# Second layer norm of the closing phase: row moments by accumulating Vector and Scalar instructions instead of bn_stats/bn_aggr, with pipeline lags re-spaced

A Trainium2 kernel in raw Bass, reviewed for correctness before it was run.

## The reference

~~~python
import numpy as np
import jax
import jax.numpy as jnp
def _softmax(x, axis=-1):
    return jax.nn.softmax(x, axis=axis)
def _gelu(x):
    return jax.nn.gelu(x, approximate=True)
def _silu(x):
    return jax.nn.silu(x)
def _sigmoid(x):
    return jax.nn.sigmoid(x)
def _layernorm(x, axis=-1, eps=1e-05):
    m = jnp.mean(x, axis=axis, keepdims=True)
    v = jnp.var(x, axis=axis, keepdims=True)
    return (x - m) / jnp.sqrt(v + eps)
def _scatter_add(tgt, idx, src, axis=0):
    return tgt.at[idx].add(src)
def _segment_sum(src, seg, n):
    return jax.ops.segment_sum(src, seg, n)
kernel_name = 'mk_seq_preln_d1_jaxref_r4_46ddff'
def setup_inputs(seed: int=0):
    np.random.seed(seed)
    _w = jnp.asarray
    def _L0_attn_setup():
        import jax, jax.numpy as jnp
        import numpy as np
        B, L, D, H = (1, 512, 256, 16)
        d = D // H
        def _forward(x, Wqkv_w, Wqkv_b, out_w, out_b, W_static, Lambda_raw, Gamma, gate_w1, gate_b1, gate_w2, gate_b2):
            Bb, Ll, Dm = x.shape
            Hh = Gamma.shape[0]
            dd = Dm // Hh
            scale = 1.0 / np.sqrt(dd)
            qkv = (x @ Wqkv_w + Wqkv_b).reshape(Bb, Ll, 3, Hh, dd)
            q = jnp.transpose(qkv[:, :, 0], (0, 2, 1, 3))
            k = jnp.transpose(qkv[:, :, 1], (0, 2, 1, 3))
            v = jnp.transpose(qkv[:, :, 2], (0, 2, 1, 3))
            scores = jnp.einsum('bhid,bhjd->bhij', q, k) * scale
            causal_mask = jnp.triu(jnp.full((Ll, Ll), -10000.0, dtype=scores.dtype), 1)
            attn = jax.nn.softmax(scores + causal_mask, axis=-1)
            y_softmax = jnp.einsum('bhij,bhjd->bhid', attn, v)
            retention = 1.0 - jax.nn.sigmoid(Lambda_raw)
            k_stp = k * scale
            def step(state, inp):
                q_t, k_t, v_t = inp
                hebbian = v_t[..., :, None] * k_t[..., None, :]
                state = retention * state + Gamma * hebbian
                y_t = jnp.einsum('bhij,bhj->bhi', W_static + state, q_t)
                return (state, y_t)
            state0 = jnp.zeros((Bb, Hh, dd, dd), x.dtype)
            qT = jnp.moveaxis(q, 2, 0)
            kT = jnp.moveaxis(k_stp, 2, 0)
            vT = jnp.moveaxis(v, 2, 0)
            _, ys = jax.lax.scan(step, state0, (qT, kT, vT))
            y_stp = jnp.moveaxis(ys, 0, 2)
            g = jax.nn.gelu(x @ gate_w1 + gate_b1, approximate=False)
            alpha = jax.nn.sigmoid(g @ gate_w2 + gate_b2)
            alpha = jnp.transpose(alpha, (0, 2, 1))[..., None]
            y = alpha * y_softmax + (1.0 - alpha) * y_stp
            y = jnp.transpose(y, (0, 2, 1, 3)).reshape(Bb, Ll, Dm)
            return y @ out_w + out_b
        key = jax.random.key(seed)
        ks = jax.random.split(key, 8)
        s = 1.0 / np.sqrt(D)
        return {'x': jax.random.normal(ks[0], (B, L, D), jnp.float32), 'Wqkv_w': jax.random.normal(ks[1], (D, 3 * D), jnp.float32) * s, 'Wqkv_b': jnp.zeros((3 * D,), jnp.float32), 'out_w': jax.random.normal(ks[2], (D, D), jnp.float32) * s, 'out_b': jnp.zeros((D,), jnp.float32), 'W_static': jnp.zeros((H, d, d), jnp.float32), 'Lambda_raw': jax.random.uniform(ks[3], (H, d, d), jnp.float32, -3.0, 3.0), 'Gamma': jax.random.uniform(ks[4], (H, d, d), jnp.float32, -0.5 / np.sqrt(d), 0.5 / np.sqrt(d)), 'gate_w1': jax.random.normal(ks[5], (D, D // 2), jnp.float32) * s, 'gate_b1': jnp.zeros((D // 2,), jnp.float32), 'gate_w2': jax.random.normal(ks[6], (D // 2, H), jnp.float32) * (1.0 / np.sqrt(D // 2)), 'gate_b2': jnp.zeros((H,), jnp.float32)}
    _L0_attn_in = _L0_attn_setup()
    def _L0_ffn_setup():
        import jax, jax.numpy as jnp
        import numpy as np
        FP8_MAX = 448.0
        def quant_fp8(x):
            amax = jnp.max(jnp.abs(x)).astype(jnp.float32)
            scale = jnp.minimum(FP8_MAX / jnp.maximum(amax, 1e-12), FP8_MAX)
            x_fp8 = jnp.clip(x * scale, -FP8_MAX, FP8_MAX).astype(jnp.float8_e4m3fn)
            return (x_fp8, 1.0 / scale)
        key = jax.random.key(seed)
        k1, k2, k3 = jax.random.split(key, 3)
        B, S, IN, OUT = (4, 2048, 256, 256)
        input = jax.random.normal(k1, (B, S, IN), dtype=jnp.float32)
        bound = 1.0 / np.sqrt(IN)
        weight = jax.random.uniform(k2, (OUT, IN), dtype=jnp.float32, minval=-bound, maxval=bound)
        bias = jax.random.uniform(k3, (OUT,), dtype=jnp.float32, minval=-bound, maxval=bound)
        return {'input': input, 'weight': weight, 'bias': bias}
    _L0_ffn_in = _L0_ffn_setup()
    _d = {'L0_attn_x': _L0_attn_in['x'], 'L0_attn_Wqkv_w': _L0_attn_in['Wqkv_w'], 'L0_attn_Wqkv_b': _L0_attn_in['Wqkv_b'], 'L0_attn_out_w': _L0_attn_in['out_w'], 'L0_attn_out_b': _L0_attn_in['out_b'], 'L0_attn_W_static': _L0_attn_in['W_static'], 'L0_attn_Lambda_raw': _L0_attn_in['Lambda_raw'], 'L0_attn_Gamma': _L0_attn_in['Gamma'], 'L0_attn_gate_w1': _L0_attn_in['gate_w1'], 'L0_attn_gate_b1': _L0_attn_in['gate_b1'], 'L0_attn_gate_w2': _L0_attn_in['gate_w2'], 'L0_attn_gate_b2': _L0_attn_in['gate_b2'], 'L0_ffn_weight': _L0_ffn_in['weight'], 'L0_ffn_bias': _L0_ffn_in['bias']}
    _x0 = _d['L0_attn_x']
    _d['L0_attn_x'] = jax.random.normal(jax.random.fold_in(jax.random.key(seed), 1), (1, 4096, 256), dtype=_x0.dtype)
    del _x0
    return _d
def reference(L0_attn_x, L0_attn_Wqkv_w, L0_attn_Wqkv_b, L0_attn_out_w, L0_attn_out_b, L0_attn_W_static, L0_attn_Lambda_raw, L0_attn_Gamma, L0_attn_gate_w1, L0_attn_gate_b1, L0_attn_gate_w2, L0_attn_gate_b2, L0_ffn_weight, L0_ffn_bias):
    def _L0_attn_ref(x, Wqkv_w, Wqkv_b, out_w, out_b, W_static, Lambda_raw, Gamma, gate_w1, gate_b1, gate_w2, gate_b2):
        import jax, jax.numpy as jnp
        import numpy as np
        B, L, D, H = (1, 512, 256, 16)
        d = D // H
        def _forward(x, Wqkv_w, Wqkv_b, out_w, out_b, W_static, Lambda_raw, Gamma, gate_w1, gate_b1, gate_w2, gate_b2):
            Bb, Ll, Dm = x.shape
            Hh = Gamma.shape[0]
            dd = Dm // Hh
            scale = 1.0 / np.sqrt(dd)
            qkv = (x @ Wqkv_w + Wqkv_b).reshape(Bb, Ll, 3, Hh, dd)
            q = jnp.transpose(qkv[:, :, 0], (0, 2, 1, 3))
            k = jnp.transpose(qkv[:, :, 1], (0, 2, 1, 3))
            v = jnp.transpose(qkv[:, :, 2], (0, 2, 1, 3))
            scores = jnp.einsum('bhid,bhjd->bhij', q, k) * scale
            causal_mask = jnp.triu(jnp.full((Ll, Ll), -10000.0, dtype=scores.dtype), 1)
            attn = jax.nn.softmax(scores + causal_mask, axis=-1)
            y_softmax = jnp.einsum('bhij,bhjd->bhid', attn, v)
            retention = 1.0 - jax.nn.sigmoid(Lambda_raw)
            k_stp = k * scale
            def step(state, inp):
                q_t, k_t, v_t = inp
                hebbian = v_t[..., :, None] * k_t[..., None, :]
                state = retention * state + Gamma * hebbian
                y_t = jnp.einsum('bhij,bhj->bhi', W_static + state, q_t)
                return (state, y_t)
            state0 = jnp.zeros((Bb, Hh, dd, dd), x.dtype)
            qT = jnp.moveaxis(q, 2, 0)
            kT = jnp.moveaxis(k_stp, 2, 0)
            vT = jnp.moveaxis(v, 2, 0)
            _, ys = jax.lax.scan(step, state0, (qT, kT, vT))
            y_stp = jnp.moveaxis(ys, 0, 2)
            g = jax.nn.gelu(x @ gate_w1 + gate_b1, approximate=False)
            alpha = jax.nn.sigmoid(g @ gate_w2 + gate_b2)
            alpha = jnp.transpose(alpha, (0, 2, 1))[..., None]
            y = alpha * y_softmax + (1.0 - alpha) * y_stp
            y = jnp.transpose(y, (0, 2, 1, 3)).reshape(Bb, Ll, Dm)
            return y @ out_w + out_b
        return _forward(x, Wqkv_w, Wqkv_b, out_w, out_b, W_static, Lambda_raw, Gamma, gate_w1, gate_b1, gate_w2, gate_b2)
    def _L0_ffn_ref(input, weight, bias):
        import jax, jax.numpy as jnp
        import numpy as np
        FP8_MAX = 448.0
        def quant_fp8(x):
            amax = jnp.max(jnp.abs(x)).astype(jnp.float32)
            scale = jnp.minimum(FP8_MAX / jnp.maximum(amax, 1e-12), FP8_MAX)
            x_fp8 = jnp.clip(x * scale, -FP8_MAX, FP8_MAX).astype(jnp.float8_e4m3fn)
            return (x_fp8, 1.0 / scale)
        prev_shape = input.shape
        x2d = input.reshape(-1, weight.shape[1])
        w_fp8, w_scale = quant_fp8(weight)
        x_fp8, x_scale = quant_fp8(x2d)
        acc = jnp.matmul(x_fp8.astype(jnp.float32), w_fp8.astype(jnp.float32).T)
        out2d = (acc * (x_scale * w_scale) + bias).astype(jnp.bfloat16)
        out = out2d.reshape(*prev_shape[:-1], weight.shape[0]).astype(input.dtype)
        return out
    x = L0_attn_x
    x = x + _L0_attn_ref(_layernorm(x, axis=-1), L0_attn_Wqkv_w, L0_attn_Wqkv_b, L0_attn_out_w, L0_attn_out_b, L0_attn_W_static, L0_attn_Lambda_raw, L0_attn_Gamma, L0_attn_gate_w1, L0_attn_gate_b1, L0_attn_gate_w2, L0_attn_gate_b2)
    x = x + _L0_ffn_ref(_layernorm(x, axis=-1), L0_ffn_weight, L0_ffn_bias)
    return x
_drawn_inputs = setup_inputs
def setup_inputs(seed=0):
    import zlib
    import numpy as np
    out = dict(_drawn_inputs(seed))
    spreads = {'L0_attn_Wqkv_b': (0.0, 0.1),
     'L0_attn_out_b': (0.0, 0.1),
     'L0_attn_W_static': (0.0, 0.1),
     'L0_attn_gate_b1': (0.0, 0.653),
     'L0_attn_gate_b2': (0.0, 0.567)}
    factors = {}
    for name, (base, spread) in spreads.items():
        noise = np.random.default_rng([zlib.crc32(name.encode()), seed]).standard_normal(out[name].shape)
        drawn = base * np.exp(spread * noise) if base else spread * noise
        out[name] = jnp.asarray(drawn.astype(out[name].dtype))
    for name, factor in factors.items():
        out[name] = (out[name] * factor).astype(out[name].dtype)
    return out
~~~

## The kernel before

This version passed the check below.

Parts that the change does not touch are left out, as marked.

~~~python
from contextlib import ExitStack
import concourse.bass as bass
from concourse import mybir
F32 = mybir.dt.float32
BF16 = mybir.dt.bfloat16
F16 = mybir.dt.float16
I32 = mybir.dt.int32
ALU = mybir.AluOpType
ACT = mybir.ActivationFunctionType
AX = mybir.AxisListType
P = 128
T, D, H = 4096, 256, 16
HD = D // H
CH = 512
NCH = T // CH
TPC = CH // P
NT = T // P
GH = 4
NG = H // GH
HALF = 2
HPH = H // HALF
GATE = D // 2
VW = 32
VN = HD + 1
SPLIT_Q = (0, 0, 1)
SPLIT_K = (0, 1, 0)
KS = len(SPLIT_Q) * HD
KR = KS + 2
SIDES = 2
SIDE = P // SIDES
PAIRS = GH // SIDES
GAIN = 64.0
SHIFT_UNIT = 2.0 ** 15
X_GAIN = 2.0 ** 10
W_GAIN = 2.0 ** 13
SPLIT_PRODUCTS = ((0, 0), (0, 1), (1, 0))
SCALE = HD ** -0.5
SCORE_SCALE = SCALE / GAIN ** 2
MASKED = -10000.0 / SCORE_SCALE
EPS = 1e-5
# ... lines 41 to 43 left out
EXPONENT_BITS = 0x7F800000
ORDER = (3, 4, 5, 6, 7, 2, 1, 0)
FIRST = 5
FIRST_USERS = 3
LONG_END = 1 + max(s for s in range(NCH) if ORDER[s] >= FIRST)
KEY_TILES = tuple(TPC * (c + 1) for c in ORDER)
TILE_AT = tuple(sum(KEY_TILES[:s]) for s in range(NCH))
TILES = sum(KEY_TILES)
MAXES = tuple(GH * TPC * (c + 1) for c in ORDER)
MAX_AT = tuple(sum(MAXES[:s]) for s in range(NCH))
N_MAX = sum(MAXES)
ITEMS = [(s, n) for s in range(NCH) for n in range(MAXES[s])]
AHEAD = MAXES[0] + MAXES[1]
SHIFT_LEAD = 1
OUT_LEAD = 2
BLOCKS = CH // 4
PAIR = CH // 2
PLACES = 2
Q_PAD = CH + PLACES
UNITS = 64
SWEEP = 16
N_SWEEPS = UNITS // SWEEP
BATCH = 4
N_BATCHES = UNITS // BATCH
SWEEP_BATCHES = SWEEP // BATCH
BURST = 2 * BATCH
N_BURSTS = UNITS // BURST
SWEEP_BURSTS = SWEEP // BURST
STATES = 4
PERIOD = TILES // N_BATCHES
LAST_PERIOD = 8
SLOT_AT, V_AFTER, KQ_AFTER, LAG_AFTER = 4, 1, 1, 2
P_SLOTS = 3
V_LAG = 2
WHOLE = 2
S_BANKS = 3
M_BANKS = 4
O_BANK = S_BANKS + M_BANKS
O_SPARE, SPARE_FROM = S_BANKS, 5
PLAIN_TILE = "USSMMvSSMMw"
BURST_TILE = "USSMMRMMSSMMV"
SCAN_TILE = "USSRvSSMMw"
LAG_TILE = "USSMMVSSMMR"
ALL_BANKS = S_BANKS + M_BANKS
RING = 2 * BATCH
UNITS_PER_CHUNK = 7
STORES_PER_CHUNK = 16 * (3 + 2 + 1)
LOADS_PER_CHUNK = 16 * 2
N_SCALE = 6
N_WEIGHTS = 11
PAD = 1024
STACK_LOADS = SIDES * len(SPLIT_K)
SHIFTED = 16 * 2 * SIDES
FIRST_USE = {0: "first", 2: "long", 3: "rest"}
LOADS = {
# ... lines 99 to 111 left out
PAIRS_FIRST = MAXES[0] // SIDES
PAIRS_AT = {5: (2, 3, 4, 5), 6: (0, 1, 2, 3, 4, 5), 7: (0, 1, 2, 3, 4, 5)}
PROJ_BANK, FIRST_MAX_BANK, TAIL_MAX_BANK, ROWS_BANK = 2, 4, 0, 6
EARLY_PAIRS = {6: 1}
MAX_BANKS = (FIRST_MAX_BANK, TAIL_MAX_BANK)
EARLY = [name for name in LOADS if LOADS[name][2] < 0]
LATER = [name for name in LOADS if LOADS[name][2] >= 0]
# ... lines 119 to 127 left out
def recurrence_steps(last):
    period = LAST_PERIOD if last else PERIOD
    moves, slots = {}, {}
    def add(at, t, *step):
        at.setdefault(max(t, 0), []).append(step)
    for B in range(N_BATCHES):
# ... lines 134 to 279 left out
FIRST_STEPS = first_steps()
# ... lines 281 to 284 left out
FIRST_TURNS, TURNS = turn_numbers(FIRST_STEPS), [turn_numbers(steps) for steps in STEPS]
TURNS_AT = [len(FIRST_TURNS) + sum(len(TURNS[n]) for n in range(group)) for group in range(NG)]
TURN_CREDIT = 2 * NCH
FIRST_LAGS = 1
STEP_LAGS = N_SWEEPS
FIRST_EMPTIED = emptied_before(FIRST_STEPS, {})[0]
# ... lines 291 to 294 left out
def preln_attention_ffn_kernel(nc, x, wqkv, bqkv, out_w, out_b, w_static, lam, gamma, gate_w1,
                               gate_b1, gate_w2, gate_b2, ffn_wt, ffn_b, out):
    ctx = ExitStack()
    with ctx:
        def sb(name, shape, dt=F32, where=ctx):
            return where.enter_context(nc.sbuf_tensor(name, shape, dt))
        def sem(name):
            return ctx.enter_context(nc.semaphore(name))
        PS = ctx.enter_context(nc.psum_tensor("PS", [P, 8, CH], F32))
        qk_parts = nc.dram_tensor("qk_parts", [2, 2 * D, T], F16).ap()
        qkv_t = nc.dram_tensor("qkv_t", [3 * D, T], F32).ap()
        v_rows = nc.dram_tensor("v_rows", [NG, P, NT, GH * VN], F32).ap()
        y_soft = nc.dram_tensor("y_soft", [T, D], F32).ap()
        y_stp_t = nc.dram_tensor("y_stp_t", [HALF, P, PAD + T], F32).ap()
# ... lines 309 to 368 left out
        sums_made, scanned = free_sem("sums_made", 2), sem("scanned")
        carried, weighed = free_sem("carried", HALF * HD // BATCH), free_sem("weighed", 2 * BATCH)
        lag_products, lag_ready = sem("lag_products"), free_sem("lag_ready", 1)
        lag_emptied = free_sem("lag_emptied", STEP_LAGS)
        lag_weighted = free_sem("lag_weighted", 1)
        middle_scaled, middle_made = sem("middle_scaled"), free_sem("middle_made", 1)
        weights_peak = sem("weights_peak")
        gains_ready, weights_made = sem("gains_ready"), sem("weights_made")
        burst_done = free_sem("burst_done", 2)
        stp_stored = [free_sem(f"stp_stored{k}", 16) for k in range(2)]
        soft_loaded = [sem(f"soft_loaded{k}") for k in range(2)]
        x_again = [sem(f"x_again{k}") for k in range(2)]
        stp_turned, diff_made, diff_weighted = free_sem("stp_turned", 2), free_sem("diff_made", 2), sem("diff_weighted")
        xb_made, y_made, y_turned = free_sem("xb_made", 2), free_sem("y_made", 2), sem("y_turned")
        yt_evac, attn_ready, x1_made = free_sem("yt_evac", 2), free_sem("attn_ready", 2), free_sem("x1_made", 2)
        stats2, mv2, rstd2, nmr2 = sem("stats2"), sem("mv2"), sem("rstd2"), sem("nmr2")
        xn2_made, amax_made, amax_all = sem("xn2_made"), sem("amax_made"), sem("amax_all")
        scale_chain, peak_ready = sem("scale_chain"), sem("peak_ready")
        scaled_ahead, trial_made = sem("scaled_ahead"), sem("trial_made")
        scaled, exponent_done, magic_done = sem("scaled"), sem("exponent_done"), sem("magic_done")
        shifted, rounded, r_turned = sem("shifted"), free_sem("rounded", 2), free_sem("r_turned", 2)
        rt_evac, ffn_ready = free_sem("rt_evac", 2), free_sem("ffn_ready", 2)
        ffn_biased, ffn_turned, out_made = free_sem("ffn_biased", 2), free_sem("ffn_turned", 2), free_sem("out_made", 2)
        out_stored = [free_sem(f"out_stored{k}", 16) for k in range(2)]
        early = ctx.enter_context(ExitStack())
        Q_st = sb("Q_st", [P, NCH, PAIRS, CH], F16, where=early)
        K_first = sb("K_first", [P, PAIRS, FIRST * CH], F16, where=early)
        decay_x = sb("decay_x", [P, HALF * SWEEP_BATCHES, BATCH * (BLOCKS + 1)], where=early)
        sum_e = sb("sum_e", [P, HALF, HD, PLACES, VW], where=early)
        lag_sum = sb("lag_sum", [P, HALF, P], where=early)
        pmax = sb("pmax", [P, 2, GH * TPC, NCH], where=early)
        neg_max = sb("neg_max", [P, 2, GH * TPC], where=early)
        pro = ExitStack()
        with pro:
# ... lines 403 to 441 left out
            with nc.Block() as block:
# ... lines 443 to 514 left out
                def _(pool):
                    def power(c1):
                        pool.wait_ge(var_done, c1)
                        pool.tensor_tensor(rstd[:, :], var_eps[:, :], neg_half[:, :], ALU.pow).then_inc(rstd_done, 1)
                    def low_half(c):
                        pool.wait_ge(high_done, c + 1)
# ... lines 521 to 673 left out
                def _(act):
# ... lines 675 to 677 left out
                    for dst, src in [
# ... lines 679 to 687 left out
                        act.dma_start(dst, src).then_inc(weights_loaded, 16)
                    def columns(it, par):
                        for c in range(HALF):
                            act.wait_ge(xnt_ready, it * 4 + par * 2 + c + 5)
                            act.wait_ge(proj_ready, it * 14 + par * 7 + 7)
                            act.activation(xn_t[:, par, 0, c, :], PS[:, c, :], ACT.Identity, scale=X_GAIN).then_inc(xnt_high, 1)
                    def products(it, par):
                        act.wait_ge(stored[par], it * STORES_PER_CHUNK + STORES_PER_CHUNK)
                        for u in range(4):
                            act.wait_ge(proj_ready, it * 14 + par * 7 + u + 15)
                            act.activation(proj[:, par, u, :], PS[:, PROJ_BANK + u % 2, :], ACT.Identity,
                                           bias=chan_bias[:, u:u + 1], scale=chan_gain[:, u:u + 1]).then_inc(proj_evac, 1)
                        for u in range(4, 6):
                            act.wait_ge(proj_ready, it * 14 + par * 7 + u + 15)
                            act.activation(proj[:, par, u, :], PS[:, PROJ_BANK + u % 2, :], ACT.Identity,
                                           bias=bqkv_sb[:, u:u + 1], scale=w_unit[:, 3:4]).then_inc(proj_evac, 1)
                        act.wait_ge(proj_ready, it * 14 + par * 7 + 21)
                        act.wait_ge(z_ready, it * 2 + par + 1)
# ... lines 706 to 708 left out
                    def rows_and_logits(it, par):
                        for half in range(HALF):
                            act.wait_ge(vrow_ready, it * 4 + par * 2 + half + 1)
                            for n in range(HALF):
                                ins = act.activation(vaug[:, par, half * HALF + n, :, :, 0:HD],
                                                     PS[:, ROWS_BANK + half, :].rearrange("p (j g h d) -> p g j h d", j=TPC, g=HALF, h=GH)[:, n],
                                                     ACT.Identity)
                            ins.then_inc(vrow_evac, 1)
                        act.wait_ge(z_ready, it * 2 + par + 3)
                        act.activation(z[:, bass.ds(it * (2 * TPC) + par * TPC, TPC), :],
# ... lines 719 to 748 left out
                def _(dve):
                    def moments(it, par):
# ... lines 751 to 753 left out
                        for j in range(TPC):
                            ins = dve.bn_stats(stats[:, j, :], xin[:, par, j, :])
                        ins.then_inc(stats_done, 1)
                        dve.wait_ge(stats_done, c1)
                        dve.sem_inc(beats, 1)
                        for j in range(TPC):
                            ins = dve.bn_aggr(mv[:, j, :], stats[:, j, :])
                        ins.then_inc(mv_done, 1)
                        dve.wait_ge(mv_done, c1)
                        dve.tensor_scalar(var_eps[:, :], mv[:, :, 1], EPS, None, ALU.add).then_inc(var_done, 1)
                    def normalise(it, par):
                        dve.wait_ge(rstd_done, it * 2 + par + 1)
                        dve.wait_ge(xnt_ready, it * 4 + par * 2 + 2)
                        for j in range(TPC):
                            ins = dve.tensor_scalar(xn[:, par, j, :], xin[:, par, j, :], mv[:, j, 0:1],
                                                    rstd[:, j:j + 1], ALU.subtract, ALU.mult)
                        ins.then_inc(xn_ready, 1)
                    def split(it, par):
                        dve.wait_ge(proj_evac, it * 14 + par * 7 + 11)
# ... lines 773 to 796 left out
                    dve.wait_ge(peak_found, 3)
                    dve.tensor_scalar(w_unit[:, 0:1], w_unit[:, 2:3], 1e-30, None, ALU.max).then_inc(unit_ready, 1)
                    dve.wait_ge(unit_ready, 1)
                    dve.tensor_scalar(w_unit[:, 1:2].bitcast(I32), w_unit[:, 0:1].bitcast(I32), EXPONENT_BITS, None,
# ... lines 801 to 803 left out
                    dve.wait_ge(peak_found, 4)
                    dve.tensor_scalar(w_unit[:, 2:3], w_unit[:, 0:1], W_GAIN, None, ALU.mult).then_inc(unit_ready, 1)
                    dve.tensor_scalar(w_unit[:, 3:4], w_unit[:, 1:2], 1.0 / (W_GAIN * X_GAIN), None, ALU.mult)\
                        .then_inc(unit_ready, 1)
# ... lines 808 to 813 left out
                    dve.wait_ge(scales_ready, 3)
                    dve.tensor_scalar(bounds[:, :], bounds[:, :], 1e-30, None, ALU.max).then_inc(scales_ready, 1)
                    dve.wait_ge(scales_ready, 4)
                    dve.reciprocal(ratio[:, :], bounds[:, 0:HALF]).then_inc(scales_ready, 1)
# ... lines 818 to 823 left out
                    dve.wait_ge(bounds_ready, 4)
                    dve.tensor_scalar(chan_scale[:, 0:HALF], ratio[:, :], GAIN, None, ALU.mult).then_inc(bounds_ready, 1)
                    dve.reciprocal(chan_scale[:, HALF:4], ratio[:, :]).then_inc(bounds_ready, 1)
                    dve.wait_ge(bounds_ready, 6)
# ... lines 828 to 831 left out
                    dve.wait_ge(unit_ready, 4)
                    dve.tensor_scalar(chan_gain[:, :], chan_scale[:, :], w_unit[:, 3:4], None, ALU.mult).then_inc(scales_ready, 1)
                    low_columns(0, 0)
                    low_weights(w_parts[:, 1, :, 2 * D:3 * D], wqkv_sb[:, :, 2 * D:3 * D], w_parts[:, 0, :, 2 * D:3 * D], 2)
# ... lines 836 to 838 left out
                    n_setup = 1
                    def link(ins):
                        nonlocal n_setup
                        n_setup += 1
                        ins.then_inc(dve_setup, 1)
                        dve.wait_ge(dve_setup, n_setup)
                    def set_recurrence():
# ... lines 846 to 920 left out
        with att:
# ... lines 922 to 940 left out
            with nc.Block() as block:
# ... lines 942 to 1040 left out
                def _(pool):
                    def columns(B):
                        first = (B // SWEEP_BATCHES % HALF) * HD + B % SWEEP_BATCHES * BATCH
                        return slice(first, first + BATCH)
# ... lines 1045 to 1062 left out
                    def block_sums(g, B):
                        n1 = g * N_BATCHES + B + 1
                        own = sums[:, B % 2]
                        for k in range(0, BATCH, 2):
                            slot = BATCH * (B % 2) + k
                            pool.wait_ge(u_scaled, g * UNITS + BATCH * B + k + 2)
                            pool.tensor_tensor(pairs[:, B % 2, k:k + 2], pairs[:, B % 2, k:k + 2],
                                               v_exp[:, slot:slot + 2, 1:CH:2], ALU.add).then_inc(pair_made, 1)
                        pool.wait_ge(carried, n1)
                        pool.sem_inc(beats, 1)
                        pool.tensor_copy(own[:, :, 0], carry[:, columns(B)]).then_inc(sums_made, 1)
                        pool.wait_ge(pair_made, n1 * 2)
                        pool.sem_inc(beats, 1)
                        pool.tensor_tensor(own[:, :, 1:], pairs[:, B % 2, :, 0:PAIR:2],
                                           decay[:, 1, columns(B)].unsqueeze(2).broadcast_to([P, BATCH, BLOCKS]), ALU.mult)\
                            .then_inc(quad_scaled, 1)
                        pool.wait_ge(quad_scaled, n1)
                        pool.tensor_tensor(own[:, :, 1:], own[:, :, 1:], pairs[:, B % 2, :, 1:PAIR:2], ALU.add)\
                            .then_inc(sums_made, 1)
                    def weigh(g, B):
                        n1 = g * N_BATCHES + B + 1
                        own = odd[:, B % 2]
                        whole, middle = own[:, :, 0:2 * BLOCKS:2], own[:, :, 1:2 * BLOCKS:2]
                        pool.wait_ge(scanned, n1)
                        pool.sem_inc(beats, 1)
                        pool.tensor_copy(carry[:, columns(B)], own[:, :, 2 * BLOCKS]).then_inc(carried, 1)
                        pool.tensor_tensor(middle, whole,
                                           decay[:, 1, columns(B)].unsqueeze(2).broadcast_to([P, BATCH, BLOCKS]), ALU.mult)\
                            .then_inc(middle_scaled, 1)
                        pool.wait_ge(middle_scaled, n1)
                        pool.tensor_tensor(middle, middle, pairs[:, B % 2, :, 0:PAIR:2], ALU.add).then_inc(middle_made, 1)
                        pool.wait_ge(burst_done, g * N_BURSTS + B // 2 + 1)
                        pool.wait_ge(middle_made, n1 + 1)
                        q = q_rows[:, B // SWEEP_BATCHES % 2].rearrange("p (c e) -> p c e", e=PLACES)
                        for k in range(BATCH):
# ... lines 1098 to 1264 left out
                def _(act):
                    def walk(group, steps):
                        for step in steps:
# ... lines 1268 to 1275 left out
                            elif kind == "scale":
                                col = (s // SWEEP % HALF) * HD + s % SWEEP
                                B = s // BATCH
# ... lines 1279 to 1301 left out
                def _(dve):
                    def walk(group, steps):
                        for step in steps:
# ... lines 1305 to 1339 left out
                            elif kind == "scan":
# ... lines 1341 to 1343 left out
                                dve.tensor_tensor_scan(odd[:, s % 2].rearrange("p u (x e) -> p (u x) e", e=2)[:, :, 0],
                                                       decay_x[:, s % (HALF * SWEEP_BATCHES), :],
                                                       sums[:, s % 2].rearrange("p u x -> p (u x)"), 0.0, ALU.mult, ALU.add)\
                                    .then_inc(scanned, 1)
                    dve.sem_inc(begun, 1)
                    dve.memset(PS[:, O_BANK, :], 0.0).then_inc(ones_ready, 1)
                    walk(0, FIRST_STEPS)
                    for group in range(NG):
                        walk(group, STEPS[group])
        early.close()
        fin = ExitStack()
        with fin:
            x1 = sb("x1", [P, NT, D], where=fin)
            xn2 = sb("xn2", [P, NT, D], where=fin)
            alpha = sb("alpha", [P, NT, H], where=fin)
            soft = sb("soft", [P, 2, TPC, D], where=fin)
            stp = sb("stp", [P, 2, HALF, CH], where=fin)
            xres = sb("xres", [P, 2, TPC, D], where=fin)
            xb = sb("xb", [P, 2, TPC, D], where=fin)
            diff = sb("diff", [P, 2, TPC, D], where=fin)
            y = sb("y", [P, 2, TPC, D], where=fin)
            y_t = sb("y_t", [P, 2, HALF, CH], where=fin)
            stats = sb("stats2", [P, TPC, 6], where=fin)
            mv = sb("mv2", [P, TPC, 2], where=fin)
            rstd = sb("rstd2", [P, 2 * TPC], where=fin)
            var_eps = sb("var_eps2", [P, 2 * TPC], where=fin)
            neg_mean = sb("neg_mean", [P, 2 * TPC], where=fin)
            nmr = sb("nmr2", [P, 2 * TPC], where=fin)
            amax = sb("amax", [P, NCH], where=fin)
            small = sb("small", [P, 8], where=fin)
            trial = sb("trial", [P, TPC], where=fin)
            peaks = sb("peaks", [P, P], where=fin)
            scl = sb("scl", [P, 2, TPC * D], where=fin)
            magic = sb("magic", [P, 2, TPC * D], where=fin)
            moved = sb("moved", [P, 2, TPC * D], where=fin)
            r_bf = sb("r_bf", [P, 2, TPC, D], BF16, where=fin)
            r_t = sb("r_t", [P, 2, HALF, CH], BF16, where=fin)
            ffn_t = sb("ffn_t", [P, 2, HALF, CH], BF16, where=fin)
            o_f = sb("o_f", [P, 2, TPC, D], where=fin)
            x_rows = x.rearrange("(n b p e) d -> p n b (e d)", p=P, b=2, e=PLACES)
            soft_rows = y_soft.rearrange("(n b p e) v -> p n b (e v)", p=P, b=2, e=PLACES)
            out_rows = out.rearrange("(n b p e) d -> p n b (e d)", p=P, b=2, e=PLACES)
            def tiles(it, par):
                return bass.ds(it * (2 * TPC) + par * TPC, TPC)
            def chunk(it, par):
                return bass.ds(it * 2 + par, 1)
            def pipeline(engine, *stages):
                depth = max(lag for lag, _ in stages)
                peeled = depth + depth % 2
# ... lines 1393 to 1403 left out
            with nc.Block() as block:
                @block.sync
                def _(sp):
# ... lines 1407 to 1417 left out
                    with sp.Fori(0, NCH // 2) as it:
                        for par in range(2):
                            sp.wait_ge(out_made, it * 2 + par + 3)
                            sp.sem_inc(beats, 1)
                            sp.dma_start(out_rows[:, chunk(it, par)], o_f[:, par]).then_inc(out_stored[par], 16)
                    for par in range(2):
                        sp.wait_ge(out_stored[par], 16 * (NCH // 2 + 1))
                @block.gpsimd
                def _(pool):
                    def weigh(it, par):
                        pool.wait_ge(gate_chain, 3)
                        pool.wait_ge(diff_made, it * 2 + par + 3)
                        pool.tensor_tensor(diff[:, par].rearrange("p j (h v) -> p j h v", h=H),
                                           diff[:, par].rearrange("p j (h v) -> p j h v", h=H),
                                           alpha[:, tiles(it, par), :].unsqueeze(3).broadcast_to([P, TPC, H, HD]),
                                           ALU.mult).then_inc(diff_weighted, 1)
                    def power(it, par):
                        pool.wait_ge(var2, it * 2 + par + 1)
                        own = slice(par * TPC, (par + 1) * TPC)
                        pool.tensor_tensor(rstd[:, own], var_eps[:, own], neg_half[:, :], ALU.pow).then_inc(rstd2, 1)
                        pool.wait_ge(rstd2, it * 2 + par + 1)
                        pool.tensor_tensor(nmr[:, own], neg_mean[:, own], rstd[:, own], ALU.mult).then_inc(nmr2, 1)
                    def residual(it, par):
                        pool.wait_ge(x_again[par], it * 16 + 16)
                        pool.wait_ge(x1_made, it * 2 + par + 1)
                        pool.tensor_tensor(xb[:, par], xres[:, par],
                                           outb_sb[:, :].unsqueeze(1).broadcast_to([P, TPC, D]), ALU.add)\
                            .then_inc(xb_made, 1)
                    pipeline(pool, (1, residual), (0, weigh), (2, power))
                    pool.tensor_scalar(trial[:, :], neg_half[:, :], neg_half[:, 0:1], FP8_MAX, ALU.mult, ALU.min)\
                        .then_inc(trial_made, 1)
                    def scale(n):
                        pool.wait_ge(shifted, n - 1)
                        pool.tensor_scalar(scl[:, n % 2], xn2[:, n * TPC:(n + 1) * TPC, :].rearrange("p j n -> p (j n)"),
                                           small[:, 4:5], FP8_MAX, ALU.mult, ALU.min).then_inc(scaled_ahead, 1)
                    pool.wait_ge(scale_chain, N_SCALE)
                    for n in range(2, NCH):
                        scale(n)
                @block.tensor
                def _(pe):
                    def turn_stp(it, par):
                        pe.wait_ge(soft_loaded[par], it * LOADS_PER_CHUNK + LOADS_PER_CHUNK)
                        pe.wait_ge(y_made, it * 2 + par + 1)
                        for half in range(HALF):
# ... lines 1462 to 1474 left out
                    def project(it, par):
                        pe.wait_ge(yt_evac, it * 4 + par * 2 + 4)
                        pe.wait_ge(x1_made, it * 2 + par + 2)
                        for j in range(TPC):
                            for c in range(HALF):
# ... lines 1480 to 1503 left out
                    def turn_ffn(it, par):
                        pe.wait_ge(ffn_biased, it * 2 + par + 3)
                        pe.wait_ge(out_made, it * 2 + par + 1)
                        turned = PS[:, 6 + par, :].bitcast(BF16)
                        for j in range(TPC):
                            for f in range(HALF):
                                mm = pe.transpose(turned[:, j * D + f * P:j * D + (f + 1) * P],
                                                  ffn_t[:, par, f, j * P:(j + 1) * P], ident_bf[:, :])
                        mm.then_inc(ffn_turned, 1)
                    pipeline(pe, (0, turn_rounded), (1, turn_ffn), (0, ffn))
                @block.scalar
                def _(act):
                    def columns(it, par):
                        act.wait_ge(y_turned, it * 2 + par + 1)
                        act.wait_ge(attn_ready, it * 2 + par + 1)
                        for c in range(HALF):
                            act.activation(y_t[:, par, c, :], PS[:, 4 + c, :], ACT.Identity).then_inc(yt_evac, 1)
                    def normalise(it, par):
                        act.wait_ge(nmr2, it * 2 + par + 1)
                        for j in range(TPC):
                            row = bass.ds(it * (2 * TPC) + par * TPC + j, 1)
                            ins = act.activation(xn2[:, row, :], x1[:, row, :], ACT.Identity,
                                                 bias=nmr[:, par * TPC + j:par * TPC + j + 1],
                                                 scale=rstd[:, par * TPC + j:par * TPC + j + 1])
                        ins.then_inc(xn2_made, 1)
                    act.wait_ge(gate_chain, 1)
                    act.activation(alpha[:, :, :], z[:, :, :], ACT.Exp, scale=-1.0).then_inc(gate_exp, 1)
                    pipeline(act, (1, columns), (2, normalise))
                    def rounded_columns(it, par):
                        act.wait_ge(r_turned, it * 2 + par + 3)
                        act.wait_ge(ffn_ready, it * 2 + par + 1)
                        act.activation(r_t[:, par].rearrange("p c t -> p (c t)"), PS[:, par, :].bitcast(BF16),
                                       ACT.Identity).then_inc(rt_evac, 1)
                    def dequantise(it, par):
                        act.wait_ge(ffn_ready, it * 2 + par + 3)
                        act.wait_ge(ffn_turned, it * 2 + par + 1)
                        for f in range(HALF):
                            ins = act.activation(ffn_t[:, par, f, :], PS[:, 2 + 2 * par + f, :], ACT.Identity,
                                                 bias=ffnb_sb[:, f:f + 1], scale=small[:, 6:7])
                        ins.then_inc(ffn_biased, 1)
                    act.wait_ge(scale_chain, N_SCALE)
                    pipeline(act, (0, rounded_columns), (0, dequantise))
                @block.vector
                def _(dve):
                    def by_head(rows):
                        return rows.rearrange("p j (h i) -> p j h i", h=HPH)
                    def recurrence(par, half):
                        return PS[:, 2 * par + half, :].rearrange("p (j i h) -> p j h i", j=TPC, i=HD)
                    def difference(it, par):
                        dve.wait_ge(stp_turned, it * 2 + par + 3)
                        for f in range(HALF):
                            cols = slice(f * P, (f + 1) * P)
                            ins = dve.tensor_tensor(by_head(diff[:, par, :, cols]), recurrence(par, f),
                                                    by_head(soft[:, par, :, cols]), ALU.subtract)
                        ins.then_inc(diff_made, 1)
                    def merge(it, par):
                        dve.wait_ge(diff_weighted, it * 2 + par + 1)
                        for f in range(HALF):
                            cols = slice(f * P, (f + 1) * P)
                            ins = dve.tensor_tensor(by_head(y[:, par, :, cols]), recurrence(par, f),
                                                    by_head(diff[:, par, :, cols]), ALU.subtract)
                        ins.then_inc(y_made, 1)
                    def add_attention(it, par):
                        n1 = it * 2 + par + 1
                        dve.wait_ge(attn_ready, it * 2 + par + 3)
                        dve.wait_ge(xb_made, it * 2 + par + 3)
                        dve.tensor_tensor(x1[:, tiles(it, par), :],
                                          PS[:, 6:8, :].rearrange("p b (j n) -> p (b j) n", n=D), xb[:, par], ALU.add)\
                            .then_inc(x1_made, 1)
                        dve.wait_ge(x1_made, it * 2 + par + 3)
                        dve.sem_inc(beats, 1)
                        for j in range(TPC):
                            ins = dve.bn_stats(stats[:, j, :], x1[:, bass.ds(it * (2 * TPC) + par * TPC + j, 1), :]
                                               .rearrange("p a n -> p (a n)"))
                        ins.then_inc(stats2, 1)
                        dve.wait_ge(stats2, n1)
                        dve.sem_inc(beats, 1)
                        for j in range(TPC):
                            ins = dve.bn_aggr(mv[:, j, :], stats[:, j, :])
                        ins.then_inc(mv2, 1)
                        dve.wait_ge(mv2, n1)
                        own = slice(par * TPC, (par + 1) * TPC)
                        dve.tensor_scalar(neg_mean[:, own], mv[:, :, 0], -1.0, None, ALU.mult)
                        dve.tensor_scalar(var_eps[:, own], mv[:, :, 1], EPS, None, ALU.add).then_inc(var2, 1)
                    def largest(it, par):
                        dve.wait_ge(xn2_made, it * 2 + par + 1)
                        dve.tensor_reduce(amax[:, bass.ds(it * 2 + par, 1)],
                                          xn2[:, tiles(it, par), :].rearrange("p j n -> p (j n)"), AX.X, ALU.max,
                                          apply_absolute_value=True).then_inc(amax_made, 1)
                    dve.tensor_tensor(z[:, :, :], z[:, :, :], b2_sb[:, :].unsqueeze(1).broadcast_to([P, NT, H]), ALU.add)\
                        .then_inc(gate_chain, 1)
                    dve.wait_ge(gate_exp, 1)
                    dve.tensor_scalar(alpha[:, :, :], alpha[:, :, :], 1.0, None, ALU.add).then_inc(gate_chain, 1)
                    dve.wait_ge(gate_chain, 2)
                    dve.reciprocal(alpha[:, :, :], alpha[:, :, :]).then_inc(gate_chain, 1)
                    pipeline(dve, (1, merge), (0, difference), (2, add_attention), (3, largest))
                    dve.wait_ge(amax_made, NCH)
                    dve.tensor_reduce(small[:, 0:1], amax[:, :], AX.X, ALU.max).then_inc(peak_ready, 1)
                    dve.wait_ge(peak_ready, 1)
                    dve.tensor_copy(peaks[:, :], small[:, 0:1].broadcast_to([P, P])).then_inc(peak_ready, 1)
                    n_scale = 0
                    def link(ins):
                        nonlocal n_scale
                        n_scale += 1
                        ins.then_inc(scale_chain, 1)
                        dve.wait_ge(scale_chain, n_scale)
                    dve.wait_ge(amax_all, 1)
                    link(dve.tensor_reduce(small[:, 1:2], PS[:, 4, 0:P], AX.X, ALU.max))
                    link(dve.tensor_scalar(small[:, 2:3], small[:, 1:2], 1e-12, None, ALU.max))
                    link(dve.reciprocal(small[:, 3:4], small[:, 2:3]))
                    link(dve.tensor_scalar(small[:, 4:5], small[:, 3:4], FP8_MAX, FP8_MAX, ALU.mult, ALU.min))
                    link(dve.reciprocal(small[:, 5:6], small[:, 4:5]))
                    link(dve.tensor_tensor(small[:, 6:7], small[:, 5:6], w_step[:, :], ALU.mult))
                    def quantise(it, par):
                        n1 = it * 2 + par + 1
                        if isinstance(it, int):
                            dve.tensor_scalar(scl[:, par], xn2[:, tiles(it, par), :].rearrange("p j n -> p (j n)"),
                                              small[:, 4:5], FP8_MAX, ALU.mult, ALU.min).then_inc(scaled, 1)
                            dve.wait_ge(scaled, n1)
                        else:
                            dve.wait_ge(scaled_ahead, n1 - 2)
                            dve.sem_inc(beats, 1)
                        dve.tensor_scalar(magic[:, par].bitcast(I32), scl[:, par].bitcast(I32), EXPONENT_BITS, None,
                                          ALU.bitwise_and).then_inc(exponent_done, 1)
                        dve.wait_ge(exponent_done, n1)
                        dve.tensor_scalar(magic[:, par], magic[:, par], FP8_MIN_NORMAL, ROUND_TO_3_BITS, ALU.max,
                                          ALU.mult).then_inc(magic_done, 1)
                        dve.wait_ge(magic_done, n1)
                        dve.scalar_tensor_tensor(out=moved[:, par], in0=scl[:, par], scalar=-FP8_MAX, in1=magic[:, par],
                                                 op0=ALU.max, op1=ALU.add).then_inc(shifted, 1)
                        dve.wait_ge(shifted, n1)
                        dve.wait_ge(r_turned, n1)
                        dve.tensor_tensor(r_bf[:, par].rearrange("p j n -> p (j n)"), moved[:, par], magic[:, par],
                                          ALU.subtract).then_inc(rounded, 1)
# ... lines 1638 to 1644 left out
def kernel(L0_attn_x, L0_attn_Wqkv_w, L0_attn_Wqkv_b, L0_attn_out_w, L0_attn_out_b, L0_attn_W_static,
# ... lines 1646 to 1670 left out
    args = {n: nc.dram_tensor(n, a.shape, F32, kind="ExternalInput").ap() for n, a in inputs.items()}
    out = nc.dram_tensor("out", [T, D], F32, kind="ExternalOutput").ap()
# ... lines 1673 to 1676 left out
~~~

## The change

The closing phase normalises `x1` before the FFN. The change takes the row sum for free from the residual add, through `accum_out` on a per-tile `scalar_tensor_tensor`, and moves the sum of squared deviations to ScalarE as a `Square` activation with bias `neg_mean`. VectorE then only scales the sums, which removes the `bn_stats`/`bn_aggr` chain and its waits. A new `variance` stage is added, and `power`, `normalise` and `largest` each move one lag later so the extra engine hop is hidden.

~~~diff
--- before.py
+++ after.py
@@ -380,9 +380,9 @@
         x_again = [sem(f"x_again{k}") for k in range(2)]
         stp_turned, diff_made, diff_weighted = free_sem("stp_turned", 2), free_sem("diff_made", 2), sem("diff_weighted")
         xb_made, y_made, y_turned = free_sem("xb_made", 2), free_sem("y_made", 2), sem("y_turned")
         yt_evac, attn_ready, x1_made = free_sem("yt_evac", 2), free_sem("attn_ready", 2), free_sem("x1_made", 2)
-        stats2, mv2, rstd2, nmr2 = sem("stats2"), sem("mv2"), sem("rstd2"), sem("nmr2")
+        mean2, squares_made, rstd2, nmr2 = sem("mean2"), sem("squares_made"), sem("rstd2"), sem("nmr2")
         xn2_made, amax_made, amax_all = sem("xn2_made"), sem("amax_made"), sem("amax_all")
         scale_chain, peak_ready = sem("scale_chain"), sem("peak_ready")
         scaled_ahead, trial_made = sem("scaled_ahead"), sem("trial_made")
         scaled, exponent_done, magic_done = sem("scaled"), sem("exponent_done"), sem("magic_done")
@@ -1362,10 +1362,11 @@
             xb = sb("xb", [P, 2, TPC, D], where=fin)
             diff = sb("diff", [P, 2, TPC, D], where=fin)
             y = sb("y", [P, 2, TPC, D], where=fin)
             y_t = sb("y_t", [P, 2, HALF, CH], where=fin)
-            stats = sb("stats2", [P, TPC, 6], where=fin)
-            mv = sb("mv2", [P, TPC, 2], where=fin)
+            sums_x = sb("sums_x", [P, 2 * TPC], where=fin)
+            squares = sb("squares", [P, 2 * TPC], where=fin)
+            squared_x = sb("squared_x", [P, D], where=fin)
             rstd = sb("rstd2", [P, 2 * TPC], where=fin)
             var_eps = sb("var_eps2", [P, 2 * TPC], where=fin)
             neg_mean = sb("neg_mean", [P, 2 * TPC], where=fin)
             nmr = sb("nmr2", [P, 2 * TPC], where=fin)
@@ -1442,9 +1443,9 @@
                         pool.wait_ge(x1_made, it * 2 + par + 1)
                         pool.tensor_tensor(xb[:, par], xres[:, par],
                                            outb_sb[:, :].unsqueeze(1).broadcast_to([P, TPC, D]), ALU.add)\
                             .then_inc(xb_made, 1)
-                    pipeline(pool, (1, residual), (0, weigh), (2, power))
+                    pipeline(pool, (1, residual), (0, weigh), (3, power))
                     pool.tensor_scalar(trial[:, :], neg_half[:, :], neg_half[:, 0:1], FP8_MAX, ALU.mult, ALU.min)\
                         .then_inc(trial_made, 1)
                     def scale(n):
                         pool.wait_ge(shifted, n - 1)
@@ -1517,8 +1518,16 @@
                         act.wait_ge(y_turned, it * 2 + par + 1)
                         act.wait_ge(attn_ready, it * 2 + par + 1)
                         for c in range(HALF):
                             act.activation(y_t[:, par, c, :], PS[:, 4 + c, :], ACT.Identity).then_inc(yt_evac, 1)
+                    def deviate(it, par):
+                        act.wait_ge(mean2, it * 2 + par + 1)
+                        for j in range(TPC):
+                            n = par * TPC + j
+                            row = bass.ds(it * (2 * TPC) + par * TPC + j, 1)
+                            ins = act.activation(squared_x[:, :], x1[:, row, :].rearrange("p a n -> p (a n)"), ACT.Square,
+                                                 bias=neg_mean[:, n:n + 1], accum_out=squares[:, n:n + 1])
+                        ins.then_inc(squares_made, 1)
                     def normalise(it, par):
                         act.wait_ge(nmr2, it * 2 + par + 1)
                         for j in range(TPC):
                             row = bass.ds(it * (2 * TPC) + par * TPC + j, 1)
@@ -1527,9 +1536,9 @@
                                                  scale=rstd[:, par * TPC + j:par * TPC + j + 1])
                         ins.then_inc(xn2_made, 1)
                     act.wait_ge(gate_chain, 1)
                     act.activation(alpha[:, :, :], z[:, :, :], ACT.Exp, scale=-1.0).then_inc(gate_exp, 1)
-                    pipeline(act, (1, columns), (2, normalise))
+                    pipeline(act, (1, columns), (3, normalise), (2, deviate))
                     def rounded_columns(it, par):
                         act.wait_ge(r_turned, it * 2 + par + 3)
                         act.wait_ge(ffn_ready, it * 2 + par + 1)
                         act.activation(r_t[:, par].rearrange("p c t -> p (c t)"), PS[:, par, :].bitcast(BF16),
@@ -1563,29 +1572,24 @@
                             ins = dve.tensor_tensor(by_head(y[:, par, :, cols]), recurrence(par, f),
                                                     by_head(diff[:, par, :, cols]), ALU.subtract)
                         ins.then_inc(y_made, 1)
                     def add_attention(it, par):
-                        n1 = it * 2 + par + 1
                         dve.wait_ge(attn_ready, it * 2 + par + 3)
                         dve.wait_ge(xb_made, it * 2 + par + 3)
-                        dve.tensor_tensor(x1[:, tiles(it, par), :],
-                                          PS[:, 6:8, :].rearrange("p b (j n) -> p (b j) n", n=D), xb[:, par], ALU.add)\
-                            .then_inc(x1_made, 1)
+                        for j in range(TPC):
+                            row = bass.ds(it * (2 * TPC) + par * TPC + j, 1)
+                            ins = dve.scalar_tensor_tensor(out=x1[:, row, :].rearrange("p a n -> p (a n)"),
+                                                           in0=PS[:, 6 + j // 2, (j % 2) * D:(j % 2 + 1) * D], scalar=1.0,
+                                                           in1=xb[:, par, j, :], op0=ALU.mult, op1=ALU.add,
+                                                           accum_out=sums_x[:, par * TPC + j:par * TPC + j + 1])
+                        ins.then_inc(x1_made, 1)
                         dve.wait_ge(x1_made, it * 2 + par + 3)
-                        dve.sem_inc(beats, 1)
-                        for j in range(TPC):
-                            ins = dve.bn_stats(stats[:, j, :], x1[:, bass.ds(it * (2 * TPC) + par * TPC + j, 1), :]
-                                               .rearrange("p a n -> p (a n)"))
-                        ins.then_inc(stats2, 1)
-                        dve.wait_ge(stats2, n1)
-                        dve.sem_inc(beats, 1)
-                        for j in range(TPC):
-                            ins = dve.bn_aggr(mv[:, j, :], stats[:, j, :])
-                        ins.then_inc(mv2, 1)
-                        dve.wait_ge(mv2, n1)
                         own = slice(par * TPC, (par + 1) * TPC)
-                        dve.tensor_scalar(neg_mean[:, own], mv[:, :, 0], -1.0, None, ALU.mult)
-                        dve.tensor_scalar(var_eps[:, own], mv[:, :, 1], EPS, None, ALU.add).then_inc(var2, 1)
+                        dve.tensor_scalar(neg_mean[:, own], sums_x[:, own], -1.0 / D, None, ALU.mult).then_inc(mean2, 1)
+                    def variance(it, par):
+                        dve.wait_ge(squares_made, it * 2 + par + 1)
+                        own = slice(par * TPC, (par + 1) * TPC)
+                        dve.tensor_scalar(var_eps[:, own], squares[:, own], 1.0 / D, EPS, ALU.mult, ALU.add).then_inc(var2, 1)
                     def largest(it, par):
                         dve.wait_ge(xn2_made, it * 2 + par + 1)
                         dve.tensor_reduce(amax[:, bass.ds(it * 2 + par, 1)],
                                           xn2[:, tiles(it, par), :].rearrange("p j n -> p (j n)"), AX.X, ALU.max,
@@ -1595,9 +1599,9 @@
                     dve.wait_ge(gate_exp, 1)
                     dve.tensor_scalar(alpha[:, :, :], alpha[:, :, :], 1.0, None, ALU.add).then_inc(gate_chain, 1)
                     dve.wait_ge(gate_chain, 2)
                     dve.reciprocal(alpha[:, :, :], alpha[:, :, :]).then_inc(gate_chain, 1)
-                    pipeline(dve, (1, merge), (0, difference), (2, add_attention), (3, largest))
+                    pipeline(dve, (1, merge), (0, difference), (4, largest), (3, variance), (2, add_attention))
                     dve.wait_ge(amax_made, NCH)
                     dve.tensor_reduce(small[:, 0:1], amax[:, :], AX.X, ALU.max).then_inc(peak_ready, 1)
                     dve.wait_ge(peak_ready, 1)
                     dve.tensor_copy(peaks[:, :], small[:, 0:1].broadcast_to([P, P])).then_inc(peak_ready, 1)
~~~

## The check

The check is the build for the chip, then a run in the instruction-level simulator with its race detector on. The run must end, and the outputs must be finite and agree with the reference within bounds. The ways it can end:

A. it passes
B. a data race: two accesses to the same memory (SBUF, PSUM or DRAM) that nothing orders, a PSUM bank conflict among them
C. a semaphore race: a wait that different increments can meet, or an increment or clear that is not ordered with a wait and can change what the wait sees
D. deadlock or hang: instructions wait on each other for ever, whether the build finds the cycle, the simulator stops, or the run times out
E. NaN or inf turns up in an output or on the way
F. wrong values: finite, but they differ from the reference by more than the check allows
G. a read of memory that was never written or still holds another tile's data, or an access out of bounds
H. the build refuses the kernel: no space, an operand or instruction that the hardware rules do not allow, or a check of the builder such as low-precision accumulation
I. the chip stops the program with an error

## The review, before the run

**Order of stages.** Step s now runs:
- DVE: merge(s-1), difference(s), largest(s-4), variance(s-3), add_attention(s-2).
- ACT: columns(s-1), normalise(s-3), deviate(s-2).
- Pool: residual(s-1), weigh(s), power(s-3).

**Deadlock.** variance(s-3) at DVE step s needs deviate(s-3), which runs at ACT step s-1. Ahead of it there stand columns(s-2) and normalise(s-4). columns(s-2) needs merge(s-2) from DVE step s-1. normalise(s-4) needs power(s-4) at Pool step s-1, which needs variance(s-4) from DVE step s-1. deviate(s-3) itself needs `mean2` from add_attention(s-3), also DVE step s-1. Every arrow points to an earlier DVE step, so there is no cycle. The visible PE waits on `y_made`, `yt_evac` and `x1_made` also look back only.

**Counts.**
- `x1_made` still rises once per chunk, on the last of four instructions, so the `+1`, `+2` and `+3` waits keep their meaning.
- `mean2`, `squares_made` and `var2` rise once per chunk and are awaited at n+1.
- Each of them has one incrementing engine.

**Peeling.** Pool and ACT go from depth 2 to 3, hence `peeled` 4. DVE already used depth 3 with `peeled` 4, so odd depths are handled. DVE depth 4 also gives 4. The tail ends with largest(7) at step 11, before `amax_made, NCH`.

**Buffers of two halves.**
- `sums_x`: written at chunk n and read after `dve.wait_ge(x1_made, it * 2 + par + 3)`. The rewrite at n+2 follows variance(n), which waited on `squares_made`, which followed `mean2`. Safe.
- `neg_mean`: now read by ACT `deviate` and by Pool `power`. The rewrite by add_attention(n+2) falls in DVE step n+4, after largest(n) in the same step. That stage waits on `xn2_made`, so normalise, power and deviate of chunk n are all done. This argument rests on `largest` being listed before `add_attention`, and it is.
- `var_eps`: variance(n+2) at step n+5 comes after largest(n). Safe.
- `rstd`, `nmr`: power(n+2) waits on `var2`, which follows largest(n). Safe.
- `squares`: deviate(n+2) waits on `mean2` of n+2, issued on DVE after variance(n). Safe.
- `x1`, `xn2`: one row per tile, never reused. ACT reads `x1` after `mean2`, which DVE raises only after its own `x1_made` wait.

**`squared_x`, the place that deserves the least trust.** It is a single [P, D] scratch. Four activations in a trip overwrite it with no wait between them. Across trips it is ordered: `squares_made`(n) → variance(n) at DVE step n+3 → add_attention(n+1) later in that step → `mean2`(n+1). Within a trip only ScalarE's program order separates the writes. The Trainium skill ("PSUM — Partial Sum Buffer") calls the ScalarE queue strict FIFO. Nobody reads the scratch, so this is write after write on one engine, not the hazardous read after write. A detector that asks for a semaphore even here would report a race.

**PSUM.** `PS[:, 6 + j // 2, (j % 2) * D:...]` matches the old `p (b j) n` view. All four reads finish before `x1_made`, and PE `project` waits on that before refilling banks 6 and 7. Each DVE instruction has one PSUM input and one SBUF input.

**Operands and space.** All are fp32, all start at partition 0, and `neg_mean[:, n:n+1]` is a valid [P, 1] bias. The tensors shown in `fin` come to about 166 KiB per partition, and the change adds just under 1 KiB. The unseen persistent tensors should leave room under about 208 KiB. `accum_out` on `scalar_tensor_tensor` is not used elsewhere in the visible code, which leaves a small build risk.

**Numerics.** The add is unchanged, since the scalar is 1.0. The mean is the sum over 256. The variance is a two-pass centred sum plus EPS, no worse than before. With `op1=ALU.add` the accumulator gives a sum whether it follows op1 or plain addition.

**Removed `beats` increments.** No visible wait uses `beats`, and other wait-then-compute pairs do without it.

Chances: A 0.70, B 0.13, C 0.02, D 0.03, E 0.01, F 0.03, G 0.02, H 0.05, I 0.01.

Forecast: A.

## The result

The version failed with a data race.

~~~text
RaceCondition: Single-core race (core 0)
WRITE(squared_x) without proper synchronization with prior op WRITE(squared_x) which is Activation instruction #2778, but this WRITE is only synchronized with Activation instructions through #2775.
Prior Instruction I-30861 : ACT Activation wait:S[mean2]>=1 out=[dt.float32@squared_x_set:[[256, 128], [1, 256]], dt.float32@squares_set:[[8, 128], [1, 1]]] in=[dt.float32@x1_set:[[8192, 128], [1, 256]], dt.float32@neg_mean_set:[[8, 128], [1, 1]], 1, 0] func=ActivationFunctionType.Square 
Current Instruction I-30862 : ACT Activation out=[dt.float32@squared_x_set:[[256, 128], [1, 256]], dt.float32@squares_set+1:[[8, 128], [1, 1]]] in=[dt.float32@x1_set+256:[[8192, 128], [1, 256]], dt.float32@neg_mean_set+1:[[8, 128], [1, 1]], 1, 0] func=ActivationFunctionType.Square 
~~~

## The repair

A later version passed the same check. Against the failing version:

~~~diff
--- before.py
+++ after.py
@@ -1359,19 +1359,18 @@
             soft = sb("soft", [P, 2, TPC, D], where=fin)
             stp = sb("stp", [P, 2, HALF, CH], where=fin)
             xres = sb("xres", [P, 2, TPC, D], where=fin)
             xb = sb("xb", [P, 2, TPC, D], where=fin)
             diff = sb("diff", [P, 2, TPC, D], where=fin)
             y = sb("y", [P, 2, TPC, D], where=fin)
             y_t = sb("y_t", [P, 2, HALF, CH], where=fin)
             sums_x = sb("sums_x", [P, 2 * TPC], where=fin)
             squares = sb("squares", [P, 2 * TPC], where=fin)
-            squared_x = sb("squared_x", [P, D], where=fin)
             rstd = sb("rstd2", [P, 2 * TPC], where=fin)
             var_eps = sb("var_eps2", [P, 2 * TPC], where=fin)
             neg_mean = sb("neg_mean", [P, 2 * TPC], where=fin)
             nmr = sb("nmr2", [P, 2 * TPC], where=fin)
             amax = sb("amax", [P, NCH], where=fin)
             small = sb("small", [P, 8], where=fin)
             trial = sb("trial", [P, TPC], where=fin)
             peaks = sb("peaks", [P, P], where=fin)
             scl = sb("scl", [P, 2, TPC * D], where=fin)
@@ -1518,19 +1517,19 @@
                         act.wait_ge(y_turned, it * 2 + par + 1)
                         act.wait_ge(attn_ready, it * 2 + par + 1)
                         for c in range(HALF):
                             act.activation(y_t[:, par, c, :], PS[:, 4 + c, :], ACT.Identity).then_inc(yt_evac, 1)
                     def deviate(it, par):
                         act.wait_ge(mean2, it * 2 + par + 1)
                         for j in range(TPC):
                             n = par * TPC + j
                             row = bass.ds(it * (2 * TPC) + par * TPC + j, 1)
-                            ins = act.activation(squared_x[:, :], x1[:, row, :].rearrange("p a n -> p (a n)"), ACT.Square,
+                            ins = act.activation(xn2[:, row, :], x1[:, row, :], ACT.Square,
                                                  bias=neg_mean[:, n:n + 1], accum_out=squares[:, n:n + 1])
                         ins.then_inc(squares_made, 1)
                     def normalise(it, par):
                         act.wait_ge(nmr2, it * 2 + par + 1)
                         for j in range(TPC):
                             row = bass.ds(it * (2 * TPC) + par * TPC + j, 1)
                             ins = act.activation(xn2[:, row, :], x1[:, row, :], ACT.Identity,
                                                  bias=nmr[:, par * TPC + j:par * TPC + j + 1],
                                                  scale=rstd[:, par * TPC + j:par * TPC + j + 1])
~~~

## Which parts matter

Each of these was run through the same check:

- only the part of the repair at lines 1527 to 1527 (from `ins = act.activation(squared_x[:, :], x1[:, row, :].rearrange("p a n -`) of the failing version: passed the check

## Why

**The lines.** `squared_x = sb("squared_x", [P, D], where=fin)` is one scratch row of 256 floats per partition. `deviate` runs four activations per trip, since TPC is 4, and each one names that whole row as its output: `ins = act.activation(squared_x[:, :], ...)`. Only the last raises a semaphore, through `ins.then_inc(squares_made, 1)` after the loop. No wait stands inside the loop.

**How the message arises.** The prior instruction I-30861 carries `wait:S[mean2]>=1`. The code waits for `it * 2 + par + 1`, so this is `it` = 0, `par` = 0. Its accumulator goes to `squares_set` at offset 0, so `n` = 0 and `j` = 0. The current instruction I-30862 reads `x1_set+256`, which is row 1 because D is 256, and accumulates into `squares_set+1`, so it is `j` = 1 of the same trip. It carries no wait.

Both write `squared_x_set:[[256, 128], [1, 256]]`, the same bytes. The `j` = 0 activation has no `then_inc`, so no wait ahead of the `j` = 1 activation could have covered it. The detector finds I-30862 synchronised with Activation instructions only through #2775, while the prior write is #2778. Program order on ScalarE does not count as synchronisation for this write after write.

The other operands of the pair do not clash. `squares` gets a separate column for each `j`, and `x1` and `neg_mean` are only read.

**The repair.** The output becomes `xn2[:, row, :]`. `row` is `it * (2 * TPC) + par * TPC + j`, so the four writes go to four different rows and no two `deviate` calls share one. This removes the shared bytes rather than hiding the report.

It creates a new pair of writes, because `normalise` later writes the same `xn2` row and that value must survive. A chain of semaphores orders the two:
- the last `deviate` activation raises `squares_made`;
- `variance` waits for it and raises `var2`;
- Pool `power` waits for `var2`, raises `rstd2`, then `nmr2`;
- `normalise` starts with `act.wait_ge(nmr2, it * 2 + par + 1)`.

The first three rows rely on the fourth activation's increment covering its predecessors. The run passed with that. `largest` waits on `xn2_made`, so it never sees the squares.

**Which parts matter.** The activation line alone, with `squared_x` still allocated, passed the check. Deleting the allocation therefore has nothing to do with the fault; it only returns 1 KiB per partition. The same line also drops `.rearrange("p a n -> p (a n)")` from the input. That leaves the same elements of `x1` and cannot bear on a clash between outputs, though it was not run by itself.

Because that one line passed, the rest of the change also stands under this check: the `accum_out` sums, the centred variance, the stage order and lags, and the removed `beats` increments.

**Not settled.** The report names the first pair only. The pairs `j` = 1, 2 and `j` = 2, 3 have the same form, but no message shows them. A scratch of four rows, or an increment on each activation with a wait for it before the next, should also remove the report; neither was run.

## On a chip

Most likely only the checker objects: nothing reads `squared_x`, since the repair deletes it and still builds, and the used results go to separate columns of `squares`. The Trainium skill ("ScalarE: Activation LUTs") says back-to-back ACTIVATEs overlap by about 93 ns, so the end of one write and the start of the next are not shown to be ordered, but no output depends on which lands last. No run on a chip is shown.

## The review in hindsight

The review named the cause and chose another letter. It called `squared_x` the place that deserves the least trust, said "Four activations in a trip overwrite it with no wait between them", and even foresaw the report. It then gave A 0.70 and B 0.13.

The step that went wrong is "this is write after write on one engine, not the hazardous read after write". That argues about harm, whereas the check asks whether something orders two accesses to the same memory. It was assumed, without support, that the detector accepts ScalarE's program order. The page it cited says the queue is strict FIFO; that orders the starts, and does not say that one write is finished before the next begins.

The visible code pointed the other way. Its unwaited back-to-back loops on one engine write separate slices: `stats[:, j, :]`, `mv[:, j, :]`, `y_t[:, par, c, :]`, `xn2[:, row, :]`. Where one engine rewrites its own bytes within a trip, a wait stands between, as with `pool.wait_ge(middle_scaled, n1)` before `middle` is rewritten, or `dve.wait_ge(exponent_done, n1)` before `magic` is. Both of those waits also guard a read of the same bytes, so they are a hint and not proof. The new loop was the exception. The review also traced a semaphore chain for the scratch across trips, then did without one inside the trip.

Its checks of counts, lags, double buffers, operands and numerics were borne out by the one-line repair that passed.

## What to carry to other kernels

When an instruction is run only for its accumulator, check where its unwanted main output goes: a scratch shared by back-to-back instructions is a write after write, and this race detector reported it here between two ScalarE instructions although nobody reads the bytes. Check that each instruction has its own destination, or that a semaphore orders the writes. A tensor that a later, semaphore-ordered step overwrites anyway served here, but trace the chain from the scratch write to the real write, and check that no reader comes before the real write.
